# A change to a kernel

A Trainium2 kernel in raw Bass. Each change is traced through the code before it is run; then its result is given, and at the end why.

## The inputs

From the reference program:

~~~python
kernel_name = 'mk_cond_seq_d4_seqx_r4_2796f5'
~~~

The reference program's inputs, by name, type and shape:

~~~text
x: float32 [4, 512, 288]
cond_1152: float32 [4, 288]
L0_cond_w_adaln: float32 [288, 1728]
L0_cond_b_adaln: float32 [1728]
L0_cond_w_qkv: float32 [288, 864]
L0_cond_b_qkv: float32 [864]
L0_cond_w_proj: float32 [288, 288]
L0_cond_b_proj: float32 [288]
L0_cond_w_gate: float32 [288, 4]
L0_cond_w1: float32 [4, 288, 1152]
L0_cond_b1: float32 [4, 1152]
L0_cond_w2: float32 [4, 1152, 288]
L0_cond_b2: float32 [4, 288]
L1_cond_W_qkv: float32 [288, 864]
L1_cond_b_qkv: float32 [864]
L1_cond_W_proj: float32 [288, 288]
L1_cond_b_proj: float32 [288]
L1_cond_W_fc1: float32 [288, 1152]
L1_cond_b_fc1: float32 [1152]
L1_cond_W_fc2: float32 [1152, 288]
L1_cond_b_fc2: float32 [288]
L1_cond_W_ada: float32 [288, 1728]
L1_cond_b_ada: float32 [1728]
L2_cond_qkv_w: float32 [288, 864]
L2_cond_qkv_b: float32 [864]
L2_cond_proj_w: float32 [288, 288]
L2_cond_proj_b: float32 [288]
L2_cond_fc1_w: float32 [288, 1152]
L2_cond_fc1_b: float32 [1152]
L2_cond_fc2_w: float32 [1152, 288]
L2_cond_fc2_b: float32 [288]
L2_cond_ada_w: float32 [288, 1728]
L2_cond_ada_b: float32 [1728]
L3_cond_qkv_w: float32 [288, 864]
L3_cond_qkv_b: float32 [864]
L3_cond_out_w: float32 [288, 288]
L3_cond_out_b: float32 [288]
L3_cond_w1: float32 [288, 1152]
L3_cond_b1: float32 [1152]
L3_cond_w2: float32 [1152, 288]
L3_cond_b2: float32 [288]
L3_cond_ada_w: float32 [288, 1728]
L3_cond_ada_b: float32 [1728]
~~~

## The kernel

This version passes the check below. Parts that the changes do not touch are left out, as marked.

~~~python
import itertools
import numpy as np
import concourse.bass as bass
from concourse import mybir
from contextlib import ExitStack
F32 = mybir.dt.float32
F32R = mybir.dt.float32r
I32 = mybir.dt.int32
ALU = mybir.AluOpType
ACT = mybir.ActivationFunctionType
AX = mybir.AxisListType
B, T, C, H, D = 4, 512, 288, 16, 18
QT = T // 128
NI = 16
NE = 4
NCH = 9
V1 = D + 1
SCALE = float(D) ** -0.5
EPS = 1e-6
R2 = 98
CW_ = 256 + 3 * 32
BIG = float(2.0 ** 100)
NLT, NHT = 256 + C, 256 + C + 128
NSC = 3 * NHT
PE_NS = {"fc1": 1650, "fc2": 400, "proj": 930, "v": 930, "v2": 930, "qk": 1650, "turnx": 500, "turno": 500,
         "s1": 230, "s2": 450, "av": 230, "no": 500, "rows": 350, "qk2": 1650, "s1b": 1700, "s2b": 3000, "av2": 2500, "no2": 500, "rt": 3100}
MID_NS = (3500, 800, 600)
S1_NS = (5000, 400, 3000)
MID_AT = (8000, 14000)
QK_LAND = 12000
STK_LAND = 16000
ST_LAND = 14000
SP_JOBS = 3
BG = 3
TURN_AT = 2
LEAD = 6
W_MID = 4
DEFER = 1
LAG = 2
RING_0 = (0, 1, 2, 3, 4, 5)
RING_A = (0, 1, 7)
RING_B = (0, 1, 4, 5)
RING_B2 = (4, 0, 5, 1)
RING_A2 = (0, 1, 2, 3, 4, 5, 6, 7)
QK_TILES = [(0, 7, 0, 0, 7 * D), (0, 7, 1, C + 2 * D, 7 * D), (7, 14, 0, 7 * D, 7 * D),
            (7, 14, 1, C + 9 * D, 7 * D), (14, 16, None, 14 * D, 4 * D)]
QK_COLS = [(0, 0, C), (C + 14 * D, C, 2 * D), (C, C + 2 * D, 14 * D)]
PIECES = [(0, e, s) for i in range(4) for e in range(NE) for s in range(3)]
PIECES += [(L, 0, s) for L in range(1, 4) for s in range(3)]
def r(ap):
    return ap.bitcast(F32R)
def view(ap, part, free, dims):
    step = ap.ap[0][0]
    return bass.AP(ap.tensor, ap.offset + part * step + free,
                   [[s * step if isp else s, n] for s, n, isp in dims])
class Waits:
    def __init__(self, e):
        self.e, self.most = e, {}
    def wait_ge(self, sem, count):
        if count > self.most.get(id(sem), 0):
            self.most[id(sem)] = count
            self.e.wait_ge(sem, count)
def plan(full, s_av, s_tn, s_fc2, s_qw):
    steps = []
    pe = [0]
    def put(*a):
        steps.append(a)
        pe[0] += PE_NS.get(a[0], 0)
# ... lines 69 to 71 left out
    def later(what, step, *a):
        rest[what] = (step, a)
    def next_hf():
        f = hf_n[0] % 2
        hf_n[0] += 1
        settle(("HF", f))
        return f
    def settle(what):
        if what in rest:
            step, a = rest.pop(what)
            step(*a)
    def bank(k):
        settle(k)
        fills[k] += 1
        if in_pair[k]:
            other[k, fills[k] - 1] = (k - 1, in_pair[k])
        return (k, fills[k] - 1)
    def pair(k):
        settle(k)
        settle(k + 1)
        fills[k] += 1
        if fills[k + 1]:
            other[k, fills[k] - 1] = (k + 1, fills[k + 1])
        in_pair[k + 1] = fills[k]
        return (k, fills[k] - 1)
    ring_of, ring_n = [RING_0], [0]
    def ring():
        ring_n[0] += 1
        return bank(ring_of[0][ring_n[0] % len(ring_of[0])])
# ... lines 101 to 119 left out
    def own(k):
        return jobs[k][0] == "f" or k < SP_JOBS
    def ahead():
        k = len(landed)
        if k >= len(jobs) or k >= n_st[0] + 2:
            return
        which = (own(k), k % 2)
        st_fill[which] += 16 * n_loads[jobs[k][0]]
        landed[k] = st_fill[which]
        put("st", jobs[k], k, left.get(k - 2))
        st_at[k] = pe[0]
    def stage(key):
        k = n_st[0]
        assert jobs[k] == key, (jobs[k], key)
        if k not in landed:
            ahead()
        n_st[0] += 1
        return k
    def arrive(key):
        k = n_st[0]
        if k not in landed:
            ahead()
        while not forced[0] and pe[0] < st_at[k] + ST_LAND:
            yield
    w_ready, w_free = {}, {}
    def split(key, dst):
        yield from arrive(key)
        k = stage(key)
        m = n_split[0]
        n_split[0] += 1
        put("split", key, k, landed[k], m, w_free.get(dst))
        yield
        put("fix", key, k, m)
        left[k] = ("split", m + 1)
        w_ready[key] = m + 1
        yield
        ahead()
        yield
# ... lines 158 to 186 left out
    def ada(L):
        for j in range(3):
            yield from arrive(("ada", L, j))
            k = stage(("ada", L, j))
            for u in range(2):
                bk = ring()
                put("ada", L, j, u, k, landed[k], bk)
                if 2 * j + u in (2, 5):
                    gr_ready[L, (2 * j + u) // 3] = bk
                else:
                    mf_ready[L, (2 * j + u) // 3] = bk
                yield
            left[k] = ("full", bk)
            ahead()
            yield
    n_norm, n_turn, n_res = [0], [0], [0]
# ... lines 203 to 205 left out
    n_xn, slot_free = [0], [0, 0]
    def stats(i, slot):
        for q in range(QT):
            put("bn", i, q, last_res[i % 4], slot)
            yield
        for it in range(3):
            put("rs", it, slot, slot_free[slot])
            yield
        put("nb", slot)
        n_norm[0] += 1
    def normed(i, slot, m):
        put("xn", i, slot, m, vw[0])
        norm_of[i] = n_xn[0]
        n_xn[0] += 1
        slot_free[slot] = 4 * n_xn[0]
    def norm(i):
        slot = 1
        yield from stats(i, slot)
        normed(i, slot, n_norm[0])
        yield
    def stats_ahead(i):
        yield from stats(i, 0)
        stats_of[i] = n_norm[0]
        yield
    stats_of = {}
    def turn_x(m, slot, L, v, b):
        for c in range(3):
            bk = ring()
            f = next_hf()
            put("turnx", c, slot, m, bk, L, v, b, f, mf_ready[L, v // 2], a_free[slot], hf_free[f])
            n_turn[0] += 1
            hf_free[f] = (s_tn, n_turn[0])
            later(bk[0], put, "turnx_lo", c, slot, bk, v, f, a_free[slot])
            a_ready[slot] = ("tn", n_turn[0])
            yield
            settle(bk[0])
    n_o = [0]
    def turn_o(slot):
        for c in range(3):
            bk = ring()
            put("turno", c, slot, n_ot[0], bk, n_o[0], a_free[slot])
            n_o[0] += 1
            later(bk[0], put, "turno_lo", c, slot, bk, n_o[0])
            a_ready[slot] = ("free", bk)
            yield
            settle(bk[0])
# ... lines 252 to 254 left out
    qkd_free = [None, None]
    def qk_in(i, p0, p1, grp, outs):
        qk_n[grp] += 12 * 16
        qk_at[i, grp] = pe[0]
        put("qkin", i, p0, p1, grp, outs, s2_done[3 if i == 12 else p1 // 2 - 1])
    at_end = (0,)
    def proj_qk2(i):
        for t in range(5):
            bk = ring()
            f = next_hf()
            put("qk2", i, t, bk, f, hf_free[f], a_ready[i % 2], w_ready["q", 2], qkd_free[i % 2])
            qw[f] += 16 if t < 4 else 32
            hf_free[f] = (s_qw[f], qw[f])
            yield
        if i > 8:
            stack(i)
    stk_at = {}
    def stack(i):
        put("stk2", i, tuple(qw), s2_done[3])
        for u in range(2):
            qk_n[u] += 4 * 16 + (6 * 16 if i == 8 else 0)
        qkd_free[i % 2] = tuple(qk_n)
        stk_at[i] = pe[0]
    def proj_qk(i):
        outs = []
        for t in range(5):
            bk = ring()
            x = n_qt[0]
            u = hh_n[0] % 3
            hh_n[0] += 1
            n_qt[0] += 1
            put("qk", i, t, bk, u, x, hh_free[u], a_ready[i % 2], w_ready["q", i // 4], qkd_free[i % 2])
            qw[u] += 16 if t < 4 else 32
            hh_free[u] = (s_qw[u], qw[u])
            later(bk[0], put, "qk_lo", i, t, bk, u, n_qt[0], qkd_free[i % 2])
            yield
            settle(bk[0])
            outs.append(tuple(qw))
            if t == 1 and i not in at_end:
                while s2_at[0] < (i - 1, 0):
                    yield
                qk_in(i, 0, 2, 0, outs[1])
            if t == 3 and i not in at_end:
                while s2_at[0] < (i - 1, 1):
                    yield
                qk_in(i, 2, 4, 1, outs[3])
        if i == 12:
            return
        if i:
            while s2_at[0] < (i - 1, 3):
                yield
        else:
            qk_in(i, 0, 2, 0, outs[1])
            qk_in(i, 2, 4, 1, outs[3])
        qk_in(i, 4, 8, 2, outs[4])
        qkd_free[i % 2] = tuple(qk_n)
        yield
    v_ready = [None] * 4
    n_av, v_done = [0], [None]
    def proj_v(i):
        for q in range(QT):
            bk = bank(2 + q)
            put("v", i, q, bk, a_ready[i % 2], w_ready["v", i // 4], v_done[0])
            v_ready[q] = bk
        a_free[i % 2] = bk
        w_free["q"] = w_free["v"] = bk
    m_n, m2_wait, mrow = [0] * 4, [None], {}
    hurry, stream = [False], []
    def s1_step():
        while stream and next(stream[0], "end") == "end":
            stream.pop(0)
    def s1_stream():
        while stream:
            s1_step()
            yield
    def s1_steps(i):
        def rows(g, last):
            bk = ring()
            put("rows", i, g, bk, last, m2_wait[0])
            m_n[g] += 4 * 16
            m2_wait[0] = (g, m_n[g])
            mrow[g] = m_n[g]
            s1_at[0] = (i, g)
# ... lines 338 to 365 left out
        def s2(st):
            g, kt = st // 4, st % 4
            exps[st] = []
            for x in range(2):
                bk = pair(2 + 2 * x)
                put("s2", i, st, x, bk, mrow[g], pb_free[st % 3])
                exps[st].append(bk)
            for _ in range(2 if i == 0 else 1):
                s1_step()
            if kt == 3:
                s2_done[g] = bk
                s2_at[0] = (i, g)
# ... lines 378 to 390 left out
        def norm_o(g):
            bk = ring()
            put("no", i, g, acc[g], bk)
            os_free[0] = bk
            return bk
# ... lines 396 to 484 left out
    def gates(i, g):
        put("gates", i, g, gr_ready[i // 4, g], gb_free[g])
        gb_ready[g] += 16
    def residual(i, q, bk, g, e_=None):
        put("res", i, q, bk, g, gb_ready[g], n_res[0], e_)
        n_res[0] += 1
        last_res[i % 4] = n_res[0]
        gb_free[g] = bk
    def project(i, q):
        bk = ring()
        a = (i + 1) % 2
        put("proj", i, q, bk, a_ready[a], w_ready["p", i // 4])
        a_free[a] = bk
        w_free["p"] = bk
        return bk
    n_cw, cw_free = [0], [None, None]
    def route(i):
        bk = ring()
# ... lines 503 to 515 left out
    def step_bg(n):
        while n > 0 and bg:
            if next(bg[0], "end") == "end":
                bg.pop(0)
            else:
                n -= 1
    def finish_bg(n):
        forced[0] = True
        step_bg(n)
        forced[0] = False
    def background():
        while True:
            step_bg(1)
            yield
    back = background()
    n_fc, n_f1, n_f2 = [0], [0], [0]
    def ffn_steps(i):
        L = i // 4
        a_n = (i + 1) % 2
        last_use = L == 0 or i % 4 == 3
        n_first = NCH * (i * NE if L == 0 else 16 + (L - 1))
        base = n_fc[0]
        tiles = [(e_, half, j, n_first + NCH * e_ + j)
                 for e_ in range(NE if L == 0 else 1) for half in range(2) for j in range(NCH)]
# ... lines 540 to 555 left out
        def fc2(x, parts):
            u, hb = hid[x]
            for s_ in parts:
# ... lines 559 to 577 left out
                if s_:
                    n_fc[0] = base + x + 1
                    hh_free[u] = done
                step_bg(BG)
                yield
        wait_lo = None
        for x in range(nu + LAG):
# ... lines 585 to 594 left out
            if x >= LAG:
                yield from fc2(x - LAG, (1,) if first else (0, 1))
    def drain(gen):
        for _ in gen:
            pass
    def weave(main, sides):
        last = [pe[0] + start for _, _, start in sides]
        for _ in main:
            for n, (side, gap, _) in enumerate(sides):
                if pe[0] >= last[n]:
                    next(side, None)
                    last[n] = pe[0] + gap
    last_fc1, turned_early = [-1], set()
    def pre(i):
        if i not in turned_early:
            yield from turn_x(norm_of[i], i % 2, i // 4, 0, i % 4)
        yield from proj_qk2(i) if i // 4 == 2 else proj_qk(i)
    def mid(i):
        L, b = i // 4, i % 4
        yield from turn_o((i + 1) % 2)
        for q in range(QT):
            bk = project(i, q)
            later(bk[0], residual, i, q, bk, 0)
            yield
            settle(bk[0])
        yield from norm(i)
        for _ in range(W_MID):
            yield
        yield from turn_x(norm_of[i], (i + 1) % 2, L, 2, b)
        if i + 2 < NI:
            if i == 0:
                yield from stats_ahead(2)
            while i + 2 not in stats_of:
                finish_bg(1)
            normed(i + 2, 0, stats_of[i + 2])
            yield
        if L == 0:
            yield
            yield
            yield from route(i)
        if i + 1 < NI:
            gates(i + 1, 0)
            yield
        if (i + 1) // 4 == 2:
            while last_fc1[0] < i - 1:
                yield
            yield from turn_x(norm_of[i + 2], i % 2, (i + 2) // 4, 0, (i + 2) % 4)
            turned_early.add(i + 2)
    ahead()
    put("x", 0)
    ahead()
    drain(norm(0))
    ada0 = ada(0)
    for _ in range(3):
        next(ada0)
    drain(split(("q", 0), "q"))
    drain(turn_x(norm_of[0], 0, 0, 0, 0))
    drain(proj_qk(0))
    drain(split(("v", 0), "v"))
    proj_v(0)
    put("x", 1)
    for _ in range(3):
        next(ada0)
    put("msk")
    forced[0] = False
    bg += [ada0, split(("wg",), "wg"), split(("p", 0), "p")]
    bg += [prep_f() for _ in range(NCH)]
    stream.append(s1_steps(0))
    for i in range(NI + 1):
        L, b = i // 4, i % 4
        if i < NI:
            nxt = pre(i + 1) if i + 1 < NI else iter(())
            if i == 0:
                nxt = itertools.chain(norm(1), nxt)
            if i + 1 < NI and (i + 1) // 4 != 2:
                stream.append(s1_steps(i + 1))
            ring_of[0] = RING_A2 if L == 2 else RING_A
            if 0 < i < NI - 2:
                bg.insert(0, stats_ahead(i + 2))
            if L == 2:
                hurry[0] = True
                drain(side)
                hurry[0] = False
            for n, turned in enumerate(at2_steps(i) if L == 2 else at_steps(i)):
                if L == 2 or n >= TURN_AT and not turned:
                    next(nxt, None)
                if n == 3 and i:
                    gates(i - 1, 1)
                step_bg(2 if i == 0 else 1)
                if i == 0 and not gb_ready[0] and (0, 0) in gr_ready:
                    gates(0, 0)
                if i == 0 and n == 8:
                    put("x", 2)
            drain(nxt)
            if i:
                finish_bg(1000)
# ... lines 691 to 725 left out
def build(nc, x_in, cond, layers, gate_w, out):
    ctx = ExitStack()
    with ctx:
        def sb(name, shape):
            return ctx.enter_context(nc.sbuf_tensor(name, shape, F32))
        def sem(name):
            return ctx.enter_context(nc.semaphore(name))
        X = sb("X", [128, B * QT, C])
        A = [sb(f"A{n}", [128, 5, T]) for n in range(2)]
        WQ = sb("WQ", [128, 3, 2 * C])
        WQL = sb("WQL", [128, 2, 2 * C])
        WV = sb("WV", [128, 3, C])
        WVL = sb("WVL", [128, 2, C])
        WP = sb("WP", [128, 3, C])
        WPL = sb("WPL", [128, 2, C])
        FH = sb("FH", [128, NCH * NHT])
        FL = sb("FL", [128, NCH * NLT])
        ST = [sb(f"ST{n}", [128, NSC]) for n in range(2)]
        B2 = [sb(f"B2{n}", [128, C]) for n in range(2)]
        B2S = sb("B2S", [2, C])
        HF = [sb(f"HF{n}", [128, T]) for n in range(2)]
        HH = [sb(f"HH{n}", [128, 2, T]) for n in range(3)]
        QS = sb("QS", [128, 8, T])
        KS = sb("KS", [128, 8, T])
        VT = sb("VT", [128, QT, H * V1 + 13])
        PB = [sb(f"PB{n}", [128, 4, T]) for n in range(3)]
        OT = sb("OT", [128, QT, CW_])
        XN = sb("XN", [128, QT, CW_])
        TM = [sb(f"TM{n}", [128, C]) for n in range(2)]
        GB = sb("GB", [128, 2, C])
        GR = sb("GR", [36, 2, C])
        MF = [sb(f"MF{n}", [128, 4, 3, 4]) for n in range(2)]
        ID = sb("ID", [128, 128])
        ON = sb("ON", [128, 128])
        CT = sb("CT", [128, 3, 4])
        SL = sb("SL", [128, 3, 4])
        BN = sb("BN", [128, 2, QT, 6])
        MV = sb("MV", [128, 2, QT, 2])
        RS = sb("RS", [128, 2, QT])
        NB = sb("NB", [128, 2, QT])
        VV = sb("VV", [128, 2, 2, QT])
        OS = sb("OS", [128, T])
        MX = [sb(f"MX{n}", [128, 16]) for n in range(2)]
        M2 = sb("M2", [128, 2, 128])
        RD = [sb(f"RD{n}", [128, 16]) for n in range(2)]
        WG = sb("WG", [128, 3, 4])
        WGL = sb("WGL", [128, 2, 4])
        GL = sb("GL", [128, QT, 4])
        GK = sb("GK", [128, QT, 4])
        GC = sb("GC", [128, QT, 4])
        GE = sb("GE", [128, QT, 4])
        CW = [sb(f"CW{n}", [128, QT, 4]) for n in range(2)]
        GM = sb("GM", [128, QT])
        GS = sb("GS", [128, QT])
        PSA = ctx.enter_context(nc.psum_tensor("PSA", [128, 8 * 512], F32))
        PS = [PSA[:, n * 512:(n + 1) * 512] for n in range(8)]
        qkd = nc.dram_tensor("qkd", [2, 2, 2 * C, T], F32, kind="Internal").ap()
        vtd = nc.dram_tensor("vtd", [T, C], F32, kind="Internal").ap()
        msk = nc.dram_tensor("msk", [2, 4, 128], F32, kind="Internal").ap()
        scr = nc.dram_tensor("scr", [B, H * T * D], F32, kind="Internal").ap()
        full = [sem(f"bank{k}_full") for k in range(8)]
        free = [sem(f"bank{k}_read") for k in range(8)]
# ... lines 788 to 827 left out
        VF = VT[:, :, :].rearrange("p a n -> p (a n)")
        x_v = x_in.rearrange("b (q p) c -> b p q c", p=128)
        o_v = out.rearrange("b (q p) c -> b p q c", p=128)
        def flat(ap):
            return ap[:, :, :].rearrange("p a n -> p (a n)")
        def w_loads(w, bias, c0, ncol, o0, o1, o2):
            def two(s):
                return view(s[:, :], 0, o0, [(1, 128, True), (o1 - o0, 2, False), (1, ncol, False)])
            return [
                (two, w[0:256, c0:c0 + ncol].rearrange("(a p) n -> p a n", a=2)),
                (lambda s: s[0:96, o2:o2 + ncol],
                 w[256:288, c0:c0 + ncol].unsqueeze(0).to_broadcast([3, 32, ncol])),
                (lambda s: s[96:98, o2:o2 + ncol],
                 bias[:, c0:c0 + ncol].to_broadcast([2, ncol])),
            ]
        def loads_of(key):
# ... lines 844 to 850 left out
            if kind == "f":
                L, e_, s_ = PIECES[key[1]]
                w = layers[L]
                w1, b1, c0 = w["w1"][e_], w["b1"][e_], s_ * 384
                def part(p0, p1, f0, n):
                    return lambda t: view(t[:, :], p0, f0, [(1, p1 - p0, True), (NHT, 3, False), (1, n, False)])
                tail = [(part(32 * c, 32 * c + 32, NLT, 128), w1[256:288, c0:c0 + 384].rearrange("p (j n) -> p j n", j=3))
                        for c in range(3)]
# ... lines 859 to 881 left out
        def split_of(key):
            if key[0] == "q":
                return flat(WQ), flat(WQL), 0, 6 * C, 4 * C, (4 * C, 2 * C)
            if key[0] == "v":
                return flat(WV), flat(WVL), 0, 3 * C, 2 * C, (2 * C, C)
            if key[0] == "p":
                return flat(WP), flat(WPL), 0, 3 * C, 2 * C, (2 * C, C)
            if key[0] == "wg":
                return flat(WG), flat(WGL), 0, 12, 8, (8, 4)
            j = key[1] % NCH
            return (FH[:, j * NHT:(j + 1) * NHT], FL[:, j * NLT:(j + 1) * NLT], key[1] % 3 * NHT, NHT, NLT,
                    (NLT, 128))
        def terms(a, wh, wl, wlast, rows=R2):
            return [(a[:, 0, :], wh[0]), (a[:, 1, :], wh[1]), (a[:, 2, :], wh[0]), (a[:, 3, :], wh[1]),
                    (a[:, 0, :], wl[0]), (a[:, 1, :], wl[1]), (a[0:rows, 4, :], wlast[0:rows])]
        def cols(t_, i, qt, rows, j):
            return view(t_[:, :, :], 32 * qt, i % 2 * H * 128 + j, [(1, rows, True), (32, 64, False)])
        def sp_program(e):
            w = Waits(e)
            w.wait_ge(s_init, 1)
            for c in range(3):
                n = 128 if c < 2 else 32
                e.dma_start(CT[0:n, c, :], cond[:, c * 128:c * 128 + n].rearrange("b k -> k b"),
                            allow_slow_non_contiguous=True).then_inc(s_c, 16)
            last_out = 0
            for kind, *a in steps:
# ... lines 908 to 946 left out
                elif kind == "qkin":
# ... lines 948 to 954 left out
                    for kind_, dst, hls in ((0, QS, (0, 1, 0)), (1, KS, (0, 0, 1))):
                        for par in range(2):
                            for blk, hl in enumerate(hls):
# ... lines 958 to 960 left out
                                r0 = 64 * par + blk * D
                                e.dma_start(dst[r0:r0 + D, p0:p1, :], src).then_inc(s_qk[grp], 16)
                elif kind == "rows":
                    i, g, (bk, n), _, _ = a
# ... lines 965 to 1036 left out
                elif kind == "gates":
# ... lines 1038 to 1041 left out
                    e.dma_start(GB[:, g, :], view(GR[:, :, :], 32 * (i // 4 % 2) + i % 4, g * C,
                                                  [(1, 1, True), (0, 128, False), (1, C, False)])).then_inc(s_gb[g], 16)
                elif kind == "out":
                    b, need = a
# ... lines 1046 to 1049 left out
        def pool_program(e):
# ... lines 1051 to 1056 left out
            w.wait_ge(s_init, 5)
            e.affine_select(out=ID[:, :], in_=ID[:, :], compare_op=ALU.not_equal, fill=1.0, base=0,
                            pattern=[[-1, 128]], channel_multiplier=1).then_inc(s_init, 1)
            e.memset(ON[:, :], 0.0).then_inc(s_init, 1)
# ... lines 1061 to 1064 left out
            for n, (v0, v1) in enumerate(((0.0, 1.0), (-BIG, 0.0))):
                e.memset(TM[n][0:4, 0:128], v0).then_inc(s_init, 1)
                w.wait_ge(s_init, 12 + 2 * n)
                e.affine_select(
                    out=TM[n][0:4, 0:128].rearrange("p (s j) -> p s j", s=4),
                    in_=TM[n][0:4, 0:128].rearrange("p (s j) -> p s j", s=4), compare_op=ALU.not_equal,
                    fill=v1, base=0, pattern=[[-1, 4], [0, 32]], channel_multiplier=1).then_inc(s_init, 1)
            w.wait_ge(s_init, 7)
            e.memset(ON[0:2, :], 1.0).then_inc(s_init, 1)
            for n in range(2):
                e.memset(B2[n][:, :], 0.0).then_inc(s_init, 1)
            for kind, *a in steps:
# ... lines 1077 to 1087 left out
                elif kind == "b2in":
                    k, kk = a
                    w.wait_ge(s_b2, kk)
                    L, e_, _ = PIECES[k]
                    e.dma_start(B2S[:, :], layers[L]["b2"][e_].to_broadcast([2, C])).then_inc(s_b2i, 16)
# ... lines 1093 to 1097 left out
                elif kind == "res":
# ... lines 1099 to 1101 left out
                    e.tensor_tensor(X[:, b * QT + q, :], X[:, b * QT + q, :], TM[m % 2][:, :],
                                    ALU.add).then_inc(s_res, 1)
                elif kind in ("dup", "otr"):
                    if kind == "dup":
# ... lines 1106 to 1109 left out
                    e.tensor_copy(OT[:, :, C:CW_].rearrange("p q (a n) -> p q a n", a=2),
                                  view(OT[:, :, :], 0, 256, [(1, 128, True), (CW_, QT, False), (0, 2, False), (1, 32, False)])
                                  ).then_inc(s_ot, 1)
                elif kind == "vt1":
# ... lines 1114 to 1116 left out
        def act_program(e):
# ... lines 1118 to 1122 left out
            for kind, *a in steps:
                if kind == "xn":
# ... lines 1125 to 1128 left out
                    for q in range(QT):
                        e.activation(XN[:, q, 0:256], X[:, b * QT + q, 0:256], ACT.Identity,
                                     bias=NB[:, slot, q:q + 1], scale=RS[:, slot, q:q + 1])
                        e.activation(XN[:, q, 256:CW_].rearrange("p (a n) -> p a n", a=3),
                                     view(X[:, :, :], 0, (b * QT + q) * C + 256, [(1, 128, True), (0, 3, False), (1, 32, False)]),
                                     ACT.Identity, bias=NB[:, slot, q:q + 1], scale=RS[:, slot, q:q + 1]).then_inc(s_xn, 1)
                elif kind == "turnx":
                    c, slot, m, (bk, n), L, v, b, f, mf, old_a, old = a
                    np_ = 128 if c < 2 else 96
                    w.wait_ge(free[mf[0]], mf[1] + 1)
                    if old is not None:
                        w.wait_ge(*old)
                    w.wait_ge(full[bk], n + 1)
                    if v == 2:
                        if old_a is not None:
                            w.wait_ge(full[old_a[0]], old_a[1] + 1)
                        w.wait_ge(s_init, 9)
                        e.activation(r(A[slot][0:np_, [0, 1, 4][c], :]), PS[bk][0:np_, :], ACT.Identity,
                                     scale=MF[L % 2][0:np_, v + 1, c, b:b + 1],
                                     bias=MF[L % 2][0:np_, v, c, b:b + 1])
                    e.activation(HF[f][0:np_, :], PS[bk][0:np_, :], ACT.Identity,
                                 scale=MF[L % 2][0:np_, v + 1, c, b:b + 1],
                                 bias=MF[L % 2][0:np_, v, c, b:b + 1]).then_inc(free[bk], 1)
                elif kind == "turno":
                    c, slot, _, (bk, n), x, old = a
                    np_ = 128 if c < 2 else 96
                    if old is not None:
                        w.wait_ge(full[old[0]], old[1] + 1)
                    w.wait_ge(full[bk], n + 1)
                    e.copy(r(A[slot][0:np_, [0, 1, 4][c], :]), PS[bk][0:np_, :]).then_inc(s_ahi, 1)
                elif kind == "qk":
                    i, t, (bk, n), u, x, old, _, _, _ = a
                    M = QK_TILES[t][4]
# ... lines 1162 to 1165 left out
                elif kind == "qk2":
                    i, t, (bk, n), f, old, _, _, _ = a
                    M = QK_TILES[t][4]
# ... lines 1169 to 1230 left out
        def dve_program(e):
            w = Waits(e)
            own = 0
            hid = 0
            for kind, *a in steps:
                if kind == "fix":
                    key, k, m = a
                    hi, _, s0, _, _, (f0, nf) = split_of(key)
                    w.wait_ge(s_whi, m + 1)
                    e.tensor_tensor(r(hi[64:R2 - 1, f0:f0 + nf]), ST[k % 2][64:R2 - 1, s0 + f0:s0 + f0 + nf],
                                    hi[64:R2 - 1, f0:f0 + nf], ALU.subtract).then_inc(s_wfix, 1)
                elif kind == "b2":
                    kk, old = a
                    u = kk % 2
                    w.wait_ge(s_b2i, 16 * (kk + 1))
                    w.wait_ge(s_init, 18)
                    if old is not None:
                        w.wait_ge(*old)
                    e.tensor_copy(r(B2[u][0:2, :]), B2S[:, :]).then_inc(s_own, 1)
                    own += 1
                    w.wait_ge(s_own, own)
                    e.tensor_tensor(r(B2[u][0:2, :]), B2S[:, :], B2[u][0:2, :], ALU.subtract).then_inc(s_own, 1)
                    own += 1
                    w.wait_ge(s_own, own)
                    e.tensor_copy(r(B2[u][0:1, :]), B2S[0:1, :]).then_inc(s_b2, 1)
                elif kind == "ada":
                    L, j, u, k, _, (bk, n) = a
                    v = 2 * j + u
                    w.wait_ge(full[bk], n + 1)
                    if v in (2, 5):
                        e.tensor_copy(GR[32 * (L % 2):32 * (L % 2) + 4, v // 3, :], PS[bk][0:4, 0:C]
                                      ).then_inc(free[bk], 1)
                    else:
                        vi = {0: 0, 1: 1, 3: 2, 4: 3}[v]
                        add = 1.0 if v in (1, 4) else 0.0
                        e.tensor_scalar(MF[L % 2][:, vi, 0:2, :], PS[bk][:, 0:8].rearrange("p (c b) -> p c b", b=4),
                                        add, None, ALU.add)
                        e.tensor_scalar(MF[L % 2][0:96, vi, 2:3, :], PS[bk][0:96, 8:12].rearrange("p (c b) -> p c b", b=4),
                                        add, None, ALU.add).then_inc(free[bk], 1)
                elif kind == "bn":
                    i, q, need, slot = a
                    b = i % 4
                    w.wait_ge(s_x[b], 16)
                    w.wait_ge(s_res, need)
                    e.bn_stats(BN[:, slot, q, :], X[:, b * QT + q, :]).then_inc(s_own, 1)
                    own += 1
                    w.wait_ge(s_own, own)
                    e.bn_aggr(MV[:, slot, q, :], BN[:, slot, q, :]).then_inc(s_own, 1)
                    own += 1
                elif kind == "rs":
                    it, slot, old = a
                    if it == 0:
                        w.wait_ge(s_own, own)
                        w.wait_ge(s_xn, old)
                        e.tensor_scalar(VV[:, slot, 0, :], MV[:, slot, :, 1], EPS, None, ALU.add).then_inc(s_own, 1)
                        own += 1
                        w.wait_ge(s_own, own)
                        e.tensor_scalar(VV[:, slot, 1, :].bitcast(I32), VV[:, slot, 0, :].bitcast(I32), 1, None,
                                        ALU.logical_shift_right).then_inc(s_own, 1)
                        own += 1
                        w.wait_ge(s_own, own)
                        e.tensor_scalar(RS[:, slot, :].bitcast(I32), VV[:, slot, 1, :].bitcast(I32),
                                        -1.0, float(0x5f3759df), ALU.mult, ALU.add).then_inc(s_own, 1)
                        own += 1
                    w.wait_ge(s_own, own)
                    e.tensor_tensor(VV[:, slot, 1, :], RS[:, slot, :], RS[:, slot, :], ALU.mult).then_inc(s_own, 1)
                    own += 1
                    w.wait_ge(s_own, own)
                    e.scalar_tensor_tensor(VV[:, slot, 1, :], VV[:, slot, 1, :], -0.5, VV[:, slot, 0, :], ALU.mult, ALU.mult
                                           ).then_inc(s_own, 1)
                    own += 1
                    w.wait_ge(s_own, own)
                    e.scalar_tensor_tensor(RS[:, slot, :], VV[:, slot, 1, :], 1.5, RS[:, slot, :], ALU.add, ALU.mult).then_inc(s_own, 1)
                    own += 1
                elif kind == "nb":
# ... lines 1306 to 1308 left out
                elif kind == "turnx_lo":
                    c, slot, (bk, n), v, f, old = a
                    np_ = 128 if c < 2 else 96
                    w.wait_ge(s_init, 9)
                    if old is not None:
                        w.wait_ge(full[old[0]], old[1] + 1)
                    w.wait_ge(free[bk], n + 1)
                    if v == 0:
                        e.tensor_copy(r(A[slot][0:np_, [0, 1, 4][c], :]), HF[f][0:np_, :]).then_inc(s_own, 1)
                        own += 1
                        w.wait_ge(s_own, own)
# ... lines 1320 to 1334 left out
                elif kind == "qk_lo":
                    i, t, (bk, n), u, x, _ = a
                    M = QK_TILES[t][4]
# ... lines 1338 to 1355 left out
                elif kind == "no":
# ... lines 1357 to 1363 left out
                    e.tensor_tensor(
                        OT[:, :, 72 * g:72 * g + 72].rearrange("p q (h d) -> p q h d", d=D), v[:, :, :, 0:D],
                        view(RD[x][:, :], 0, 0, [(1, 128, True), (4, 4, False), (1, 4, False), (0, D, False)]),
                        ALU.mult).then_inc(free[bk], 1)
                elif kind == "s1b_max":
# ... lines 1369 to 1381 left out
                elif kind == "no2":
# ... lines 1383 to 1395 left out
                    e.tensor_tensor(
                        pbf[2][:, rr * 288:(rr + 1) * 288].rearrange("p (c d) -> p c d", d=D), v[:, :, 0:D],
                        view(RD[x][:, :], 0, 0, [(1, 128, True), (1, 16, False), (0, D, False)]), ALU.mult
                    ).then_inc(free[bk], 1)
                elif kind == "res":
# ... lines 1401 to 1421 left out
                elif kind == "rtk":
                    i, j = a
                    for lo, hi, op in ((j + 1, 4, ALU.is_ge), (0, j, ALU.is_gt)):
                        if hi <= lo:
                            continue
                        src = view(GL[:, :, :], 0, j, [(1, 128, True), (4, QT, False), (0, hi - lo, False)])
                        w.wait_ge(s_own, own)
                        e.tensor_tensor(GC[:, :, lo:hi], src, GL[:, :, lo:hi], op).then_inc(s_own, 1)
                        own += 1
                        w.wait_ge(s_own, own)
                        e.tensor_tensor(GK[:, :, lo:hi], GK[:, :, lo:hi], GC[:, :, lo:hi], ALU.add).then_inc(s_own, 1)
                        own += 1
                elif kind == "rte":
# ... lines 1435 to 1441 left out
                    e.tensor_tensor(GL[:, :, :], GL[:, :, :],
                                    view(GM[:, :], 0, 0, [(1, 128, True), (1, QT, False), (0, 4, False)]),
                                    ALU.subtract).then_inc(s_gl, 1)
                elif kind == "rtw":
# ... lines 1446 to 1458 left out
                    e.tensor_tensor(CW[i % 2][:, :, :], GE[:, :, :],
                                    view(GM[:, :], 0, 0, [(1, 128, True), (1, QT, False), (0, 4, False)]),
                                    ALU.mult).then_inc(s_cw, 1)
                elif kind == "hid":
                    (bk, n), written, u = a
                    w.wait_ge(s_gelu, written)
                    e.tensor_tensor(r(HH[u][:, 1, :]), PS[bk][:, :], HH[u][:, 0, :],
                                    ALU.subtract).then_inc(free[bk], 1)
        def pe_program(e):
            w = Waits(e)
            def may_fill(bk, n):
                if n:
                    w.wait_ge(free[bk], n)
                if (bk, n) in other:
                    w.wait_ge(free[other[bk, n][0]], other[bk, n][1])
            def a_wait(ready):
                if ready[0] == "tn":
                    w.wait_ge(s_tn, ready[1])
                else:
                    w.wait_ge(free[ready[1][0]], ready[1][1] + 1)
            def token_rows(a, wh, wl, wlast, q, bk):
                tt = terms(a, wh, wl, wlast)
                for n, (x_, w_) in enumerate(tt):
                    m = e.matmul(PS[bk][:, 0:C], r(x_[:, q * 128:(q + 1) * 128]), r(w_),
                                 start=(n == 0), stop=(n == 6))
                return m
            for kind, *a in steps:
                if kind == "ada":
                    L, j, u, k, land, (bk, n) = a
                    v = 2 * j + u
                    s = ST[k % 2]
                    w.wait_ge(s_sl, 2)
                    w.wait_ge(s_stf[k % 2] if k < SP_JOBS else s_st[k % 2], land)
                    may_fill(bk, n)
                    if v in (2, 5):
                        for c in range(3):
                            kk = 128 if c < 2 else 33
                            m = e.matmul(PS[bk][0:4, 0:C], SL[0:kk, c, :],
                                         s[0:kk, c * 2 * C + u * C:c * 2 * C + u * C + C],
                                         start=(c == 0), stop=(c == 2))
                    else:
                        for c, p0, np_ in ((0, 0, 128), (1, 0, 128), (2, 0, 32), (2, 32, 32), (2, 64, 32)):
                            for x in range(3):
                                kk = 128 if x < 2 else 33
                                base = x * 2 * C + u * C + c * 128
                                m = e.matmul(PS[bk][p0:p0 + np_, 4 * c:4 * c + 4], s[0:kk, base:base + np_],
                                             SL[0:kk, x, :], start=(x == 0), stop=(x == 2))
                    m.then_inc(full[bk], 1)
                elif kind == "turnx":
                    c, slot, m, (bk, n), L, v, b, _, mf, _, _ = a
                    w.wait_ge(s_init, 6)
                    may_fill(bk, n)
                    for q in range(QT):
                        w.wait_ge(s_xn, 4 * m + q + 1)
                        if c < 2:
                            t = e.transpose(PS[bk][:, q * 128:(q + 1) * 128], XN[:, q, c * 128:(c + 1) * 128], ID[:, :])
                        else:
                            t = e.transpose(PS[bk][0:96, q * 128:(q + 1) * 128], XN[:, q, 256:CW_], ID[:, :])
                    t.then_inc(full[bk], 1)
                elif kind == "turno":
                    c, slot, done, (bk, n), x, _ = a
                    w.wait_ge(s_ot, done)
                    may_fill(bk, n)
                    for q in range(QT):
                        if c < 2:
                            t = e.transpose(PS[bk][:, q * 128:(q + 1) * 128], OT[:, q, c * 128:(c + 1) * 128], ID[:, :])
                        else:
                            t = e.transpose(PS[bk][0:96, q * 128:(q + 1) * 128], OT[:, q, 256:CW_], ID[:, :])
                    t.then_inc(full[bk], 1)
                elif kind == "qk":
                    i, t, (bk, n), u, x, _, ready, wm, _ = a
                    h0, h1, kind_, f0, M = QK_TILES[t]
                    cs = slice(f0, f0 + M)
                    tt = terms(A[i % 2], [WQ[:, 0, cs], WQ[:, 1, cs]], [WQL[:, 0, cs], WQL[:, 1, cs]], WQ[:, 2, cs])
                    a_wait(ready)
                    w.wait_ge(s_wlo, wm)
                    w.wait_ge(s_wfix, wm)
                    may_fill(bk, n)
                    for z, (x_, w_) in enumerate(tt):
                        m = e.matmul(PS[bk][0:M, :], r(w_), r(x_), start=(z == 0), stop=(z == 6))
                    m.then_inc(full[bk], 1)
                elif kind == "qk2":
# ... lines 1541 to 1563 left out
                elif kind == "s1":
# ... lines 1565 to 1567 left out
                    e.matmul(PS[bk][:, :], r(QS[64 * x:64 * x + 54, p, q * 128:(q + 1) * 128]),
                             r(KS[64 * x:64 * x + 54, p, :]), start=True, stop=True).then_inc(full[bk], 1)
                elif kind == "rows":
                    i, g, (bk, n), last, _ = a
# ... lines 1572 to 1574 left out
                elif kind == "s2":
# ... lines 1576 to 1579 left out
                    for x in range(2):
                        m = e.matmul(PS[bk + x][:, :], r(KS[64 * x:64 * x + 56, 2 * g + p, kt * 128:(kt + 1) * 128]),
                                     r(QS[64 * x:64 * x + 56, 2 * g + p, :]), start=True, stop=True)
                    m.then_inc(full[bk], 1)
                elif kind == "av":
# ... lines 1585 to 1601 left out
                elif kind == "s1b":
# ... lines 1603 to 1606 left out
                    for c in range(8):
                        for half in range(2):
                            for qt, (bk, n) in zip(qts, bks):
                                j = 16 * half + 8 * st + c
                                m = e.matmul(PS[bk][64 * half:64 * half + 64, c * 64:(c + 1) * 64],
                                             cols(QS, i, qt, D + 4, j), cols(KS, i, qt, D + 4, j), start=True, stop=True)
                                if c == 7 and half:
                                    m.then_inc(full[bk], 1)
                elif kind == "s2b":
# ... lines 1616 to 1620 left out
                    for c in range(8):
                        for half in range(2):
                            for qt, (bk, n) in zip(qts, bks):
                                j = 16 * half + 8 * st + c
                                m = e.matmul(PS[bk][64 * half:64 * half + 64, c * 64:(c + 1) * 64],
                                             cols(KS, i, qt, D + 5, j), cols(QS, i, qt, D + 5, j), start=True, stop=True)
                                if c == 7 and half:
                                    m.then_inc(full[bk], 1)
                elif kind == "av2":
# ... lines 1630 to 1635 left out
                    for jj in range(16):
                        x, y = jj // 4, jj % 4
                        for sub in range(2):
                            for half, (bk, n) in enumerate(bks):
                                o = x * 128 + sub * 64
                                m = e.matmul(PS[bk][32 * y:32 * y + 32, o:o + 64],
                                             VF[64 * half:64 * half + 64, ((2 * u + sub) * 16 + jj) * V1:((2 * u + sub) * 16 + jj) * V1 + 32],
                                             PB[u][64 * half:64 * half + 64, 2 * sub + jj // 8, jj % 8 * 64:(jj % 8 + 1) * 64],
                                             start=True, stop=True)
                                if jj == 15 and sub:
                                    m.then_inc(full[bk], 1)
# ... lines 1647 to 1689 left out
                elif kind == "fc2":
# ... lines 1691 to 1695 left out
                    if j == 0:
                        w.wait_ge(s_init, 18)
                        w.wait_ge(s_b2, n_ // NCH + 1)
                        may_fill(bk, n)
                        e.matmul(PS[bk][:, 0:C], r(ON[:, :]), r(B2[(n_ // NCH) % 2][:, :]), start=True, stop=False)
                    for z, (c, w_) in enumerate(((0, wh), (1, wh), (0, wl))):
                        m = e.matmul(PS[bk][:, 0:C], r(HH[u][:, c, tk]), r(w_), start=False,
                                     stop=(j == NCH - 1 and z == 2))
                    if j == NCH - 1:
# ... lines 1705 to 1713 left out
_NAMES = [
# ... lines 1715 to 1719 left out
def kernel(**inputs):
# ... lines 1721 to 1724 left out
    def arg(name):
        a = np.ascontiguousarray(inputs[name])
        arrays["in_" + name] = a
        return nc.dram_tensor("in_" + name, a.shape, mybir.dt.from_np(a.dtype), kind="ExternalInput").ap()
    def row(ap):
        return ap.rearrange("(a n) -> a n", a=1)
# ... lines 1731 to 1744 left out
    out = nc.dram_tensor("out_0", (B, T, C), F32, kind="ExternalOutput").ap()
# ... lines 1746 to 1749 left out
~~~

## The check

Each version is built for the chip and then run in the instruction-level simulator with its race detector on. The run must end, and the outputs must be finite and agree with the reference within bounds. A version can fail by a data race, a semaphore race, a deadlock, NaN or inf, wrong values, a read of memory that it has not written, or a refusal by the build. The simulator fills memory that was never written with NaN and refuses most reads of bytes that still belong to an earlier tile.

## Change 1, to the kernel above

~~~diff
--- before.py
+++ after.py
@@ -640,14 +640,15 @@
                 yield
             yield from turn_x(norm_of[i + 2], i % 2, (i + 2) // 4, 0, (i + 2) % 4)
             turned_early.add(i + 2)
-    ahead()
     put("x", 0)
     ahead()
-    drain(norm(0))
+    ahead()
+    drain(stats(0, 1))
     ada0 = ada(0)
     for _ in range(3):
         next(ada0)
     drain(split(("q", 0), "q"))
+    normed(0, 1, n_norm[0])
     drain(turn_x(norm_of[0], 0, 0, 0, 0))
     drain(proj_qk(0))
     drain(split(("v", 0), "v"))
@@ -1497,11 +1498,13 @@
                                          s[0:kk, c * 2 * C + u * C:c * 2 * C + u * C + C],
                                          start=(c == 0), stop=(c == 2))
                     else:
-                        for c, p0, np_ in ((0, 0, 128), (1, 0, 128), (2, 0, 32), (2, 32, 32), (2, 64, 32)):
+                        for c, np_ in ((0, 128), (1, 128), (2, 96)):
                             for x in range(3):
                                 kk = 128 if x < 2 else 33
                                 base = x * 2 * C + u * C + c * 128
-                                m = e.matmul(PS[bk][p0:p0 + np_, 4 * c:4 * c + 4], s[0:kk, base:base + np_],
+                                ch = s[0:kk, base:base + 128] if c < 2 else view(
+                                    s[:, :], 0, base, [(1, kk, True), (0, 3, False), (1, 32, False)])
+                                m = e.matmul(PS[bk][0:np_, 4 * c:4 * c + 4], ch,
                                              SL[0:kk, x, :], start=(x == 0), stop=(x == 2))
                     m.then_inc(full[bk], 1)
                 elif kind == "turnx":
~~~

### Trace

1. The diff, hunk by hunk.
 - Prologue: the first `ahead()` moves after `put("x", 0)`, so the order becomes x, st 0, st 1.
 - `drain(norm(0))` becomes `drain(stats(0, 1))`, and `normed(0, 1, n_norm[0])` moves after the split of `("q", 0)`. This moves the "xn" step on ACT; XN, s_xn, NB, RS, `norm_of`, `slot_free` are touched.
 - PE "ada": the third chunk becomes one 96-column matmul per x in place of three 32-column matmuls. Its stationary operand is a `view` of ST with dims [kk partitions], [0,3], [1,32]; the output is PS[bk][0:96, 8:12].

2. Prologue `ahead()` calls. Before: st 0 (k=0), x 0, st 1 (k=1). After: x 0, st 0, st 1. `ahead` returns if `k >= n_st[0] + 2`; with n_st = 0, k=0 and k=1 are both allowed. Same landed values, with st_fill per (own, parity). Only the queue order on SP (or wherever x loads) changes. `left.get(k-2)` is None for both. The "x" step is handled on unseen lines; s_x[0] is incremented by 16 by the x load. No dependency of x on st is visible. Closed.

3. The job order: `stage` asserts `jobs[k] == key`. Jobs order: the first three `next(ada0)` calls stage ("ada",0,0) as k=0, two units, then on the third next: yields after u=0, after u=1, then `left[0]`, `ahead()`, yield. So k=2 lands there. `arrive` checks `k not in landed`; k=0 is landed, and `forced` is presumably true in the prologue since `forced[0] = False` follows later. Then split q is k=1. Unchanged from before.

4. `normed` called with `n_norm[0]`. `stats(0,1)` as a generator ends by `put("nb", slot)` and n_norm = 1. Between there and `normed`, ada0 and split run; neither calls stats. So m = 1, as in norm(0). `vw[0]` is the other argument: XN's last reader; nothing in ada or split visibly sets it, and turn_x and OT-like use come later. `norm_of[0] = 0`, n_xn = 1, slot_free[1] = 4. `turn_x(norm_of[0], ...)` follows `normed`, so the key exists.

5. Could moving "xn" deadlock ACT? ACT's queue: previously xn then split (hi copy) etc; now the "split" step, if ACT performs it, precedes xn. Split waits for landed st 1 and `w_free.get("q")` = None. It does not depend on xn: staging fill k=1 has no prior release. DVE "fix" waits `s_whi, m+1`. DVE order: bn, rs, nb, ada copies, fix. None waits xn except `s_xn, old` with old = slot_free[1] = 0 in stats(0). PE: ada, then turnx waiting s_xn. ada waits `s_sl` and st landing; s_sl is produced outside the steps or on unseen lines. No cycle arises in what is printed.

6. NB/RS safety: "xn" waits m on an nb semaphore. Who next writes slot 1's RS? stats(1, slot 1), with `slot_free[1]=4` waited; it runs after. Is slot_free still 0 at the stats(0) call? Yes, both before and after. The order of XN writes and PE reads is through s_xn 4*0+q+1. Fine.

7. The ada matmul. `view(s[:, :], 0, base, [(1, kk, True), (0, 3, False), (1, 32, False)])` gives AP [[step,kk],[0,3],[1,32]], 96 stationary columns, repeating columns base..base+31. For c=2, base = x*576 + u*288 + 256, end +32 = x*576+u*288+288, within the row. Previously output partitions p0=0,32,64 each got the same 32 columns `base:base+32`. Same values in 96 partitions now: 0-31, 32-63, 64-95 each the 32 channels. Equal.

8. Is a step-0 dimension legal in a stationary operand? `s[...]` is F32, and the transposes and turn of XN materialise repeats rather than use step 0. The existing kernel uses 3-dim stationary `cols(QS...)` with strides [32,64], one free dim. Does moving N=4 fit? `SL[0:kk, x, :]` is [kk,4]; out [96,4]: M=96. The Trainium skill says later dims are element steps, copied as written, with nothing against zero; its fast weight load limits give a step range of -1,023 to 1,024, only for full 128-column non-fp32 weights. Shape check: lhsT free size 3×32 = 96 equals output partitions; the moving operand is 2-D and out is 2-D. A builder comparing free size rather than shape accepts it; the printed lines do not show a multi-dim stationary operand.

9. PSUM bits: start=True at c=2, x=0 clears the bank for quadrants 0-2. Columns 8:12 of the bank are overwritten; columns 0:8 groups are complete by then, data kept. Earlier the three quadrant groups did likewise. The DVE reads 0:96, 8:12: all written. Column group: output start 0, M=96, legal.

10. K rows for x=2: kk=33, partitions 0..32 of ST, landed by the load as before; the same bytes.

11. Forecast: riskiest access is the step-0 stationary view; the element match in step 7 closes its values, with builder acceptance the remaining doubt. The moved xn is closed by m = 1 in step 4. A pass is forecast, a refusal next.

Verdict before the run: it passes the check (chance of passing: 80 in 100).

### Result

The version was refused by the build.

~~~text
AssertionError: matmul: the stationary operand (lhsT) lowers to [[2016, 128], [0, 3], [1, 32]], which must be a [K, M] pattern with exactly one free dimension (got 3 dims including the partition dim); slice or rearrange lhsT so its free dims merge (the compiler back end: "RHS AP can only have one free dimension")
  line 1749, in kernel: build(nc, x, cond, layers, gate_w, out)
  line 1716, in build: block.tensor(pe_program)
  line 1507, in pe_program: m = e.matmul(PS[bk][0:np_, 4 * c:4 * c + 4], ch,
~~~

## Trying a fix

The build refuses the stationary operand of the "ada" matmul: [[2016, 128], [0, 3], [1, 32]] is 128 rows of `ST` (row length NSC = 2016) with two free dims, where one is allowed. The new `view` in `ch` brings it about at c = 2, x = 0. Step 0 cannot merge with the run of 32, so no rewriting of that pattern gives 96 columns. A repair has to supply a one-dimension operand and still fill MF on partitions 0 to 95. One 32-column matmul per x keeps the single third chunk; the DVE step can write its result three times, as `GR` already moves rows from partition 0 to 32. Restoring three matmuls per x would undo the merging. No other printed matmul has a second free dim in its stationary operand.

~~~diff
--- before.py
+++ after.py
@@ -1267,6 +1267,9 @@
                         e.tensor_scalar(MF[L % 2][:, vi, 0:2, :], PS[bk][:, 0:8].rearrange("p (c b) -> p c b", b=4),
                                         add, None, ALU.add)
-                        e.tensor_scalar(MF[L % 2][0:96, vi, 2:3, :], PS[bk][0:96, 8:12].rearrange("p (c b) -> p c b", b=4),
-                                        add, None, ALU.add).then_inc(free[bk], 1)
+                        for p0 in (0, 32, 64):
+                            m = e.tensor_scalar(MF[L % 2][p0:p0 + 32, vi, 2:3, :],
+                                                PS[bk][0:32, 8:12].rearrange("p (c b) -> p c b", b=4),
+                                                add, None, ALU.add)
+                        m.then_inc(free[bk], 1)
                 elif kind == "bn":
                     i, q, need, slot = a
@@ -1499,11 +1502,9 @@
                                          start=(c == 0), stop=(c == 2))
                     else:
-                        for c, np_ in ((0, 128), (1, 128), (2, 96)):
+                        for c, np_ in ((0, 128), (1, 128), (2, 32)):
                             for x in range(3):
                                 kk = 128 if x < 2 else 33
                                 base = x * 2 * C + u * C + c * 128
-                                ch = s[0:kk, base:base + 128] if c < 2 else view(
-                                    s[:, :], 0, base, [(1, kk, True), (0, 3, False), (1, 32, False)])
-                                m = e.matmul(PS[bk][0:np_, 4 * c:4 * c + 4], ch,
+                                m = e.matmul(PS[bk][0:np_, 4 * c:4 * c + 4], s[0:kk, base:base + np_],
                                              SL[0:kk, x, :], start=(x == 0), stop=(x == 2))
                     m.then_inc(full[bk], 1)
~~~

Each stationary operand is now a plain slice with one free dimension of 128 or 32 columns, so the refusal goes. The three DVE writes read only partitions 0 to 31, which the matmul wrote, and give MF the same 96 rows. `free[bk]` still rises once, on the last. New risks are the partition shift in `tensor_scalar`, which `GR` shows only for a copy, and a fault of the moved "xn" that the refusal hid. Both look small. Chance of passing: 86 in 100.

The patched version passed the check.

The run confirms that the build accepts the one-dimension operand, that `tensor_scalar` may read partitions 0 to 31 and write at 32 and 64, and that the moved "xn" hid no second fault; the patched version was not run on a chip. The patch cures the fault for the check. It gives up the 96-column matmul and adds two DVE instructions to each "ada" unit that fills `MF`. No run tested either hunk alone.

## Why change 1 failed

The deciding rule is the build's own, stated in its message: the stationary operand of a matmul like this one, without DoubleRow, must lower, once its free dims have merged, to a partition dimension and exactly one free dimension, whatever its element count. That 3 × 32 = 96 columns match the output `PS[bk][0:96, ...]` does not help. Before the change, `s[0:kk, base:base + np_]` was a plain slice with one free dimension, and the repetition lay in three output positions.

On a chip. The build refuses this version, so no program exists and nothing reaches a chip.

The trace in hindsight. Step 8 went wrong. It put the right question, about a step of 0 in a stationary operand, but leaned on "A builder comparing free size rather than shape accepts it", an assumption nothing printed supports. It also called `cols(QS...)` a "3-dim stationary" operand while granting it "one free dim". `cols` passes `[(1, rows, True), (32, 64, False)]`: a partition dimension and a single free dimension, so it is no precedent.

The closing remark of step 8, that the printed lines show no multi-dim stationary operand, held for the lines that the change left alone and pointed at the fault. That pattern raises the doubt without proving the rule. The range that step 8 cited, -1,023 to 1,024, bears on fast weight load and does not count free dimensions. Step 11 named the right access and kept builder acceptance as the remaining doubt, yet still forecast a pass. The accounts of the moved `ahead()` and `normed` in steps 2 to 6 reached the right result: the patched version keeps those moves and passes.

To carry over. When a change merges matmuls by giving the stationary operand a repeated or multi-dimensional view, count its free dimensions after merging: this build accepts exactly one, even if the element count equals the output's partitions.
